# A change to a kernel

A Trainium2 kernel in raw Bass. Each change is traced through the code before it is run; then its result is given, and at the end why.

## The inputs

The reference program's inputs, by name, type and shape:

~~~text
x: float32 [64, 64, 256]
cond_256: float32 [64, 64]
L0_cond_norm_w: float32 [256, 64]
L0_cond_up_w: float32 [2048, 256]
L0_cond_down_w: float32 [256, 1024]
L1_cond_attn_gamma_w: float32 [256, 64]
L1_cond_attn_beta_w: float32 [256, 64]
L1_cond_W_q: float32 [256, 256]
L1_cond_W_k: float32 [256, 256]
L1_cond_W_v: float32 [256, 256]
L1_cond_W_o: float32 [256, 256]
L1_cond_attn_alpha_w: float32 [256, 64]
L1_cond_ffn_gamma_w: float32 [256, 64]
L1_cond_ffn_beta_w: float32 [256, 64]
L1_cond_gate_w: float32 [1024, 256]
L1_cond_hidden_w: float32 [1024, 256]
L1_cond_out_w: float32 [256, 1024]
L1_cond_out_b: float32 [256]
L1_cond_ffn_alpha_w: float32 [256, 64]
L2_cond_Wd: float32 [128, 256]
L2_cond_bd: float32 [128]
L2_cond_Wu: float32 [256, 128]
L2_cond_bu: float32 [256]
L2_cond_Wdd: float32 [32768, 64]
L2_cond_bdd: float32 [32768]
L2_cond_Wdu: float32 [32768, 64]
L2_cond_bdu: float32 [32768]
L3_cond_weight: float32 [256]
L3_cond_bias: float32 [256]
L3_cond_lin_w: float32 [256, 64]
L3_cond_lin_b: float32 [256]
~~~

## The kernel

This version passes the check below. Parts that the changes do not touch are left out, as marked.

~~~python
from contextlib import ExitStack
import numpy as np
import concourse.bass as bass
from concourse import mybir
F32 = mybir.dt.float32
F32R = mybir.dt.float32r
BF16 = mybir.dt.bfloat16
ALU = mybir.AluOpType
ACT = mybir.ActivationFunctionType
AX = mybir.AxisListType
P = 128
B, L, D = 64, 64, 256
TOKENS = B * L
HALVES = D // P
CB = 8
T = CB * L
CHUNKS = TOKENS // T
# ... lines 18 to 20 left out
COND = 64
GK = COND + 2
GCOLS = 1024
GSTAGES = 2 * BN * D // (2 * GCOLS)
GSTEPS = 2 * GSTAGES
HT = T // 2
HB = CB // 2
UNITS = 2 * CHUNKS
# ... lines 29 to 31 left out
def span(c, n):
    return slice(c * n, (c + 1) * n) if isinstance(c, int) else bass.ds(c * n, n)
# ... lines 34 to 36 left out
def over_second(tile, n):
    return tile.unsqueeze(1).broadcast_to([tile.shape[0], n, tile.shape[1]])
def build(nc, xT, condT, condW, vecs, mask, genW, upT, downT, qkvoT, ffT, outT, out):
    ctx = ExitStack()
    with ctx:
# ... lines 42 to 46 left out
        def sem(name):
            return ctx.enter_context(nc.semaphore(name))
        bank = [ctx.enter_context(nc.psum_tensor(f"bank{i}", [P, 512], F32)) for i in range(4)]
        score = ctx.enter_context(nc.psum_tensor("score", [P, 4, 512], F32))
# ... lines 51 to 54 left out
        vec = sb(ctx, "vec", [P, 6, HALVES])
        w2 = sb(ctx, "w2", [P, HALVES])
        ones = sb(ctx, "ones", [P, P])
        mean1 = sb(ctx, "mean1", [P, P])
        ident = sb(ctx, "ident", [P, P])
        eps6 = sb(ctx, "eps6", [P, 2])
        eps5 = sb(ctx, "eps5", [P, 2])
# ... lines 62 to 65 left out
        LIN_B, WEIGHT, BIAS, BU, OUT_B, BD = range(6)
# ... lines 67 to 69 left out
        gb = sb(ctx, "gb", [P, 2, GCOLS], BF16)
        identb = sb(ctx, "identb", [P, P], BF16)
        both = sb(ctx, "both", [P, 32], BF16)
# ... lines 73 to 313 left out
        def split_weights(act, dve, raw, hi, lo, columns, hi_sem, lo_sem, before=0):
# ... lines 315 to 336 left out
        norm0 = Norm(ctx, "norm", SCALE0, None, bank[4])
        norm_a = norm0.next_layer(GAMMA_A, BETA_A, bank[1][:])
        norm_f = norm_a.next_layer(GAMMA_F, BETA_F, bank[4])
        k0_hi = sb(ctx, "k0_hi", [P, 2048], F32R)
# ... lines 341 to 346 left out
        def place(name, shape, dt, offset):
            return nc.alloc_sbuf_tensor_at(name, shape, dt, offset=arena + offset)
        def over(tile, name, shape, dt, offset=0):
            return nc.alloc_sbuf_tensor_at(name, shape, dt, offset=home[tile.name] + offset)
        H_AT, UPHI_AT, UPLO_AT, Q_AT, TERN_AT, YS_AT, DIAG_AT, RS_AT, G_AT, MX_AT = (
            k * 4096 for k in (0, 8, 10, 12, 14, 15, 16, 17, 18, 19))
        END_AT = 79872
# ... lines 354 to 378 left out
        wu = (place("wu0", [P, CB, D], F32, UPHI_AT), place("wu1", [P, CB, D], F32, END_AT))
# ... lines 380 to 391 left out
        def layer0_attention():
            s = ExitStack()
            with s:
# ... lines 395 to 463 left out
                out_lo = place("out_lo", [P, 2048], F32R, DIAG_AT)
                out_in = sem("f_out_in")
                out_w = [a[:].rearrange("p (k n) -> p k n", k=8) for a in (out_hi, out_lo)]
                f_hi = over(raw_a, "f_hi", [P, 4, T], F32R)
                f_lo = over(raw_a, "f_lo", [P, 4, T], F32R, 8192)
                f_h = over(raw_b, "f_h", [P, 2, T], F32)
                f_g = over(raw_b, "f_g", [P, T], F32, 4096)
                f_ys = over(norm0.sq, "f_ys", [P, HALVES, T], F32, 2048)
                fh_ready, fl_ready = sem("f_wh"), sem("f_wl")
                f_gate, f_val, f_act, f_mult = sem("f_gate"), sem("f_val"), sem("f_act"), sem("f_mult")
                f_high, f_low, f_out, f_scaled, f_done = sem("f_high"), sem("f_low"), sem("f_out"), sem("f_scaled"), sem("f_done")
# ... lines 475 to 481 left out
                smax, m_split, m_turned, m_copied = sem("a_smax"), sem("a_msplit"), sem("a_mturned"), sem("a_mcopied")
                st_ready, sexp, p_hi, p_lo = sem("a_st"), sem("a_sexp"), sem("a_phi"), sem("a_plo")
# ... lines 484 to 502 stand in the diff
                          ("f", 5), ("f", 6), ("f", 7)]
                chain_of_unit = {(2 * c + 3 if kind == "f" else 2 * c - 2 if c > 2 else 1): j for j, (kind, c) in enumerate(chains)}
                def chain_index(kind, c):
                    return chains.index((kind, c))
                def ff_part(u):
                    return ((u - FF_LAG) // 2, (u - FF_LAG) % 2) if FF_LAG <= u < UNITS + FF_LAG else None
                def schedule_a(fill, engine_iter, close):
                    for u in range(FF_LAG):
                        fill(u, chain_of_unit.get(u), chain_of_unit.get(u + 1))
                    for u in range(FF_LAG, UNITS + FF_LAG):
                        engine_iter(u, u < UNITS, u + 1 < UNITS, 0 < u <= UNITS, chain_of_unit.get(u), chain_of_unit.get(u + 1), ff_part(u), last_part(u))
                    close()
                with nc.Block() as block:
                    @block.sync
                    def _(sp):
# ... lines 518 to 524 left out
                        def load(s, par, first):
# ... lines 526 to 529 left out
                            sp.dma_start(gb[0:6, par], gen_base[:, span(s, GCOLS)]).then_inc(gin_ready[par], 16)
# ... lines 531 to 542 left out
                        def place_v(u):
# ... lines 544 to 546 left out
                            for bp in range(2):
                                for hp in range(2):
                                    dst = vB[hp * L:(hp + 1) * L, u % 2].rearrange("p s (a e) h n -> p s a e h n", e=2)[:, :, :, bp, hp]
                                    src = vT[bp * L:(bp + 1) * L].rearrange("p s a (h n) -> p s a h n", h=2)[:, :, :, hp]
# ... lines 551 to 559 left out
                        for u in range(1, UNITS):
                            place_v(u)
                        sp.wait_ge(o_ready, UNITS * 2)
                        for c in range(2):
                            load_down(sp, c)
                        sp.wait_ge(ya_ready, UNITS)
                        for c in range(2):
                            load_up(sp, c)
# ... lines 568 to 574 stand in the diff
                            for h in range(HALVES):
                                sp.dma_start(out[h * P:(h + 1) * P, span(c, T)], o[:, c % 2, h]).then_inc(sent[c % 2], 16)
# ... lines 577 to 586 left out
                    def _(pool):
# ... lines 588 to 598 left out
                        def constants():
# ... lines 600 to 603 left out
                            for hp in range(2):
                                nc.gpsimd.memset(both[hp * L:(hp + 1) * L, hp * 16:(hp + 1) * 16], 1.0).then_inc(const_ready, 1)
                                pool.wait_ge(const_ready, 4 + hp)
                            nc.gpsimd.tensor_copy(identb[:], ident[:]).then_inc(const_ready, 1)
                            for n, first in enumerate(32 * g + part for g in range(4) for part in (0, 8)):
                                if n:
                                    pool.wait_ge(const_ready, 6 + n)
                                nc.gpsimd.affine_select(out=sel[:], in_=sel[:], compare_op=ALU.not_equal, fill=1.0, base=-first,
                                                        pattern=[[-1, 8], [0, L]], channel_multiplier=1).then_inc(const_ready, 1)
                        def rest(u, j):
                            pool.wait_ge(p_hi, u * 2 + j + 1)
                            if u == 0:
                                pool.wait_ge(norm0.xr_ready, CHUNKS + 2)
# ... lines 617 to 626 left out
                        def add_feed_forward(c, half):
                            for t in range(HALVES):
# ... lines 629 to 633 left out
                                nc.gpsimd.tensor_tensor(xs, xs, f_ys[:, t], ALU.add).then_inc(f_done, 1)
                        def norm_sum(j):
# ... lines 636 to 638 left out
                            nc.gpsimd.tensor_tensor(n_y0[:], sq2[:, 0], sq2[:, 1], ALU.add).then_inc(n_sum, 1)
                        def newton(j):
                            pool.wait_ge(n_root, j * 3 + 3)
                            nc.gpsimd.tensor_tensor(n_nt[:], n_mse[:], n_y0[:], ALU.mult).then_inc(n_newton, 1)
                            for step in (1, 2):
                                pool.wait_ge(n_newton, j * 4 + step)
                                nc.gpsimd.tensor_tensor(n_nt[:], n_nt[:], n_y0[:], ALU.mult).then_inc(n_newton, 1)
                            pool.wait_ge(n_newton, j * 4 + 3)
                            nc.gpsimd.tensor_tensor(n_nt[:], n_y15[:], n_nt[:], ALU.subtract).then_inc(n_newton, 1)
                        def scale_shift(j):
# ... lines 649 to 652 left out
                            nc.gpsimd.tensor_tensor(n4, n4, over_tokens(cv[:, gamma, :, span(c, CB)]), ALU.mult).then_inc(n_norm, 1)
                            pool.wait_ge(n_norm, j * 2 + 1)
                            nc.gpsimd.tensor_tensor(n4, n4, over_tokens(cv[:, beta, :, span(c, CB)]), ALU.add).then_inc(n_norm, 1)
                        def fill(u, j, j_next):
# ... lines 657 to 664 left out
                            else:
# ... lines 666 to 672 left out
                                if u == 1:
                                    newton(j)
                                    add_attention(0)
# ... lines 676 to 696 stand in the diff
                                o_part(u - 1)
                            if j is not None:
# ... lines 699 to 702 left out
                                rest(u, 0)
                            if j_next is not None:
# ... lines 705 to 714 stand in the diff
                        split_qkvo(None, pool, raw_a[:], qkvo_hi[:], k0_lo[:], wh_ready, wl_ready)
                        n.pool_newton(pool, k)
# ... lines 717 to 721 left out
                    def _(act):
# ... lines 723 to 727 left out
                        def generated(c, m):
# ... lines 729 to 735 left out
                            nc.scalar.activation(gout[:, m // 2 % 2, m % 2 * 512:(m % 2 + 1) * 512], gen_bank(c), ACT.Copy).then_inc(gen_act, 1)
                        def take_scales(c, again):
# ... lines 738 to 741 left out
                            nc.scalar.activation(r_sb, bank[6], ACT.Copy).then_inc(rs_ready, 1)
                            nc.scalar.activation(s_sb, bank[7], ACT.Copy).then_inc(rs_ready, 1)
                        def it0(c, par, what):
                            for m in range(MT):
# ... lines 746 to 754 left out
                                if m == 7 and early(c, 1):
                                    act.wait_ge(cv_dve, 3)
                                    for h_ in range(HALVES):
                                        nc.scalar.activation(cv[:, SHIFT3, h_], bank[7][:, 384 + h_ * B:384 + (h_ + 1) * B], ACT.Tanh,
                                                             bias=vec[:, LIN_B, h_:h_ + 1]).then_inc(tanh_ready, 1)
# ... lines 760 to 785 left out
                        def k_part(u):
# ... lines 787 to 791 left out
                            for hp in range(2):
                                nc.scalar.activation(kB[:, u % 2, 0, :, :, hp * L:(hp + 1) * L].rearrange("p t b k -> p (t b) k"),
                                                     r1[:].rearrange("p (b k) -> p b k", b=CB), ACT.Copy,
                                                     scale=parity[:, hp:hp + 1]).then_inc(k_hi, 1)
# ... lines 796 to 825 left out
                        def silu(c, m):
                            act.wait_ge(f_gate, c * 8 + m + 1)
                            if c * 8 + m == 0:
                                act.wait_ge(fl_ready, 12)
                            else:
                                act.wait_ge(f_mult, c * 8 + m)
                            nc.scalar.activation(f_g[:], bank[0][:], ACT.Silu).then_inc(f_act, 1)
# ... lines 833 to 877 left out
                        def fill(u, j, j_next):
# ... lines 879 to 898 left out
                            if j is not None:
# ... lines 900 to 912 left out
                            if j_next is not None:
                                square(j_next)
# ... lines 915 to 937 stand in the diff
                                relu(last[0])
                            if ff:
                                c, m = ff[0], ff[1] * 4
                                silu(c, m)
                            if j is not None:
# ... lines 943 to 945 left out
                            if ff:
                                high(c, m)
                                silu(c, m + 1)
# ... lines 949 to 958 stand in the diff
                            if before:
                                o_part(u - 1)
                            if ff:
                                silu(c, m + 2)
                            if ahead:
# ... lines 964 to 973 stand in the diff
                                high(c, m + 3)
                            if j is not None:
# ... lines 976 to 978 left out
                            if j_next is not None:
                                square(j_next)
# ... lines 981 to 996 stand in the diff
                        k_part(0)
                        act.wait_ge(r_psum, CHUNKS * 2 - 1)
                        act.wait_ge(q_ready, CHUNKS * 4 - 4)
                        nc.scalar.activation(r_sb, bank[0][:], ACT.Copy).then_inc(rs_ready, 1)
# ... lines 1001 to 1004 left out
                        nc.scalar.activation(s_sb, bank[3][:], ACT.Copy).then_inc(rs_ready, 1)
# ... lines 1006 to 1017 left out
                    def _(dve):
                        def gated(c, par, m):
                            dve.wait_ge(val_ready, c * 8 + m + 1)
                            dve.wait_ge(g_ready, c * 8 + m + 1)
                            nc.vector.tensor_tensor(h[:, par, m], bank[2 * (m % 2) + 1][:], g[:, m % 2], ALU.mult).then_inc(h_ready, 1)
                        def quantize_weights(n):
                            if n == 0:
                                dve.wait_ge(wmean, 1)
                                nc.vector.tensor_scalar(wscale[:, 1:2], bank[5][:, 0:1], 1.0 / FF, 1e-5, ALU.mult, ALU.max).then_inc(wq, 1)
                                dve.wait_ge(wq, 1)
                                nc.vector.reciprocal(wscale[:, 2:3], wscale[:, 1:2]).then_inc(wq, 1)
                                nc.vector.tensor_scalar(wscale[:, 3:4], wscale[:, 1:2], 1.0 / 127.0, None, ALU.mult).then_inc(wq, 1)
                            if n == 1:
                                dve.wait_ge(wq, 3)
                                nc.vector.tensor_scalar(wround, raw_b[:], wscale[:, 2:3], ROUND, ALU.mult, ALU.add).then_inc(wq, 1)
                            if n == 2:
                                dve.wait_ge(wq, 4)
                                nc.vector.tensor_scalar(wround, wround, -ROUND, 1.0, ALU.add, ALU.min).then_inc(wq, 1)
# ... lines 1036 to 1226 left out
                        def norm_scale(j):
# ... lines 1228 to 1230 left out
                            else:
                                dve.wait_ge(norm0.lo_ready, CHUNKS + 2)
                            nc.vector.tensor_tensor(n_n[:], x[:, :, span(chains[j][1], T)], over_second(n_nt[:], HALVES),
                                                    ALU.mult).then_inc(n_xr, 1)
                        def norm_low(j):
                            dve.wait_ge(n_hi, j + 1)
                            to = 0 if chains[j][0] == "a" else 1
                            nc.vector.tensor_tensor(norm0.lo[:, to], n_n[:], norm0.hi[:, to].bitcast(F32), ALU.subtract).then_inc(n_lo, 1)
# ... lines 1239 to 1245 left out
                        def fill(u, j, j_next):
# ... lines 1247 to 1269 left out
                                norm_low(0)
                            if u > 0:
                                leave(u - 1)
# ... lines 1273 to 1305 stand in the diff
                                leave_ff(*ff_part(u - 1))
                            if now and u > FF_LAG:
# ... lines 1308 to 1310 left out
                            if ff:
                                c, m = ff[0], ff[1] * 4
# ... lines 1313 to 1315 left out
                            if ff:
                                low(c, m)
# ... lines 1318 to 1334 stand in the diff
                                norm_scale(j)
                            if ahead:
                                k_part(u + 1)
# ... lines 1338 to 1358 stand in the diff
                                dve.wait_ge(f_out, n + 1)
                                dve.wait_ge(f_done, n - 1)
                                ys4, o4 = (a.rearrange("p (b k) -> p b k", b=CB) for a in (f_ys[:, t], bank[t][:]))
                                nc.vector.tensor_tensor(ys4, o4, over_tokens(cv[:, ALPHA_F, t, span(c, CB)]), ALU.mult).then_inc(f_scaled, 1)
                                dve.wait_ge(f_scaled, n + 1)
# ... lines 1364 to 1388 stand in the diff
                        token_scales(last, bank[0][:])
                        diagonal(last, 0)
# ... lines 1391 to 1409 left out
                    def _(pe):
                        def hidden(c, par, m):
# ... lines 1412 to 1417 left out
                            for off, done, to in ((FF, gate_ready, bank[2 * (m % 2)]), (0, val_ready, bank[2 * (m % 2) + 1])):
                                at = slice(off + m * P, off + (m + 1) * P)
                                for k in range(HALVES):
                                    mm = product(to[:], up_hi[k][:, at], up_lo[k][:, at], norm0.hi[:, par, k],
                                                 norm0.lo[:, par, k], k == 0, k == 1)
                                mm.then_inc(done, 1)
# ... lines 1424 to 1435 left out
                        def turn_max(c, again):
# ... lines 1437 to 1440 left out
                            for i in range(4):
                                mm = nc.tensor.transpose(bank[4][:, i * P:(i + 1) * P], mx[:, i * P:(i + 1) * P], ident[:])
# ... lines 1443 to 1452 left out
                        def down(c, pair, banks=(6, 7)):
                            pe.wait_ge(q_ready, c * 4 + pair - 3)
                            for k in (2 * pair, 2 * pair + 1):
                                for t in range(HALVES):
                                    mm = nc.tensor.matmul(bank[banks[t]][:], tern[:, k, t * P:(t + 1) * P], q[:, k],
# ... lines 1458 to 1486 left out
                        def project_feature(v, what_, to):
                            par, tokens = normed(v)
                            for t in range(HALVES):
                                at = slice(t * P, (t + 1) * P)
                                for k in range(HALVES):
                                    mm = product(to[:, span(t, HT)], w[0][:, k, what_, at], w[1][:, k, what_, at],
# ... lines 1493 to 1515 left out
                        def project_v(v):
                            pe.wait_ge(k_lo, v * 2 + 2)
                            par, tokens = normed(v)
                            for a in range(2):
                                at = slice(tokens.start + a * P, tokens.start + (a + 1) * P)
                                for k in range(HALVES):
                                    mm = product(r1[:, span(a, D)], norm0.hi[:, par, k, at], norm0.lo[:, par, k, at], w[0][:, k, 2],
# ... lines 1523 to 1545 left out
                        def turned_scores(u):
                            pe.wait_ge(m_copied, u + 1)
                            for i in range(4):
# ... lines 1549 to 1554 left out
                                for n, (pq, pk) in enumerate(((0, 0), (0, 1), (1, 0))):
                                    for e in range(2):
                                        b = pair * 2 + e
                                        for g in range(4):
                                            rows = slice(32 * g, 32 * g + 32)
                                            mm = nc.tensor.matmul(score[:, g, i * P + e * L:i * P + (e + 1) * L],
# ... lines 1561 to 1563 left out
                        def weigh(u, pair):
# ... lines 1565 to 1583 left out
                            for t in range(HALVES):
                                i = pair * 2 + t
                                for e in range(2):
                                    b = pair * 2 + e
                                    for n in range(3):
                                        for g in range(4):
                                            at = t * P + e * L
                                            nc.tensor.matmul(to[32 * g:32 * g + 32, at:at + L],
                                                             vB[:, u % 2, n // 2, b].rearrange("p h (d j) -> p (h d) j", j=8)[:, :, t * 4 + g],
                                                             (pT_lo if n == 1 else pT_hi)[:, g, i, e * L:(e + 1) * L], start=(n == 0), stop=(n == 2),
                                                             tile_position=(0, 32 * g))
                                for n in range(2):
                                    for g in range(4):
                                        at = 256 + t * P
                                        mm = nc.tensor.matmul(to[32 * g:32 * g + 32, at:at + P], both[:], (pT_lo if n else pT_hi)[:, g, i],
# ... lines 1599 to 1603 left out
                        def output(u):
# ... lines 1605 to 1611 left out
                            for t in range(HALVES):
                                at = slice(t * P, (t + 1) * P)
                                for k in range(HALVES):
                                    mm = product(r0[:, span(t, HT)], w[0][:, k, 3, at], w[1][:, k, 3, at], o_hi[:, k], o_lo[:, k], k == 0, k == 1)
# ... lines 1616 to 1623 left out
                        def gate_value(c, m):
# ... lines 1625 to 1634 left out
                            for off, done, to in ((0, f_gate, bank[0]), (FF, f_val, bank[1])):
                                at = slice(off + m * P, off + (m + 1) * P)
                                for k in range(HALVES):
                                    mm = product(to[:], ff_hi[k][:, at], ff_lo[k][:, at], norm0.hi[:, 1, k],
                                                 norm0.lo[:, 1, k], k == 0, k == 1)
                                mm.then_inc(done, 1)
                        def feed_output(c, half):
# ... lines 1642 to 1644 left out
                            for i in range(4):
                                pe.wait_ge(f_low, c * 8 + half * 4 + i + 1)
                                for t in range(HALVES):
                                    at = slice(t * P, (t + 1) * P)
                                    mm = product(bank[t][:], out_w[0][:, half * 4 + i, at], out_w[1][:, half * 4 + i, at], f_hi[:, i], f_lo[:, i],
                                                 i == 0, i == 3)
                                    if i == 3:
                                        mm.then_inc(f_out, 1)
                        def fill(u, j, j_next):
# ... lines 1654 to 1664 left out
                            if j is not None and u < 3:
# ... lines 1666 to 1670 left out
                        def down_last(c):
                            pe.wait_ge(wd_ready[c % 2], (c // 2 + 1) * 32)
                            pe.wait_ge(f_done, c * 4 + 4)
                            if c == 0:
                                pe.wait_ge(o_norm, UNITS * 2)
                            else:
                                pe.wait_ge(relu_ready, c)
                            for b in range(CB):
                                tokens = span(c * CB + b, L)
                                for k in range(HALVES):
# ... lines 1681 to 1710 stand in the diff
                            if j is not None and u > FF_LAG:
                                mean(j, u)
                            if last:
                                down_last(last[0])
                            if ff:
                                c, m = ff[0], ff[1] * 4
# ... lines 1717 to 1719 left out
                            if before:
                                weigh(u - 1, 0)
# ... lines 1722 to 1728 stand in the diff
                            if now:
                                turned_scores(u)
# ... lines 1731 to 1744 stand in the diff
                            if ahead:
# ... lines 1746 to 1768 stand in the diff
                        project_q(0)
                        pe.wait_ge(mx_ready, CHUNKS)
                        for i in range(4):
                            mm = nc.tensor.transpose(bank[0][:, i * P:(i + 1) * P], mx[:, i * P:(i + 1) * P], ident[:])
                        mm.then_inc(mxT_ready, 1)
# ... lines 1774 to 1820 left out
    for w, bias, base, mid in ((a["L2_cond_Wdd"].reshape(BN, D, COND).transpose(2, 1, 0), a["L2_cond_bdd"].reshape(BN, D).T, a["L2_cond_Wd"].T, None),
                               (a["L2_cond_Wdu"].reshape(D, BN, COND).transpose(2, 1, 0), a["L2_cond_bdu"].reshape(D, BN).T, a["L2_cond_Wu"].T, None)):
# ... lines 1823 to 1848 left out
~~~

## The check

Each version is built for the chip and then run in the instruction-level simulator with its race detector on. The run must end, and the outputs must be finite and agree with the reference within bounds. A version can fail by a data race, a semaphore race, a deadlock, NaN or inf, wrong values, a read of memory that it has not written, or a refusal by the build. The simulator fills memory that was never written with NaN and refuses most reads of bytes that still belong to an earlier tile. The race detector takes semaphore waits and drains, with what follows from them, as order. Queue order serves between TensorE's matmuls and transposes, except in the row-tile case below; on another engine it does not order a compute instruction's write after an earlier compute instruction's read, whatever the distance. It also counts as data races, when nothing orders them, two engines on one PSUM bank and 32-partition quadrant, reads included; two matmuls from different row tiles of one tiling mode into one bank and quadrant; and two Pool instructions in which different Q7 cores both read or both write the same 16 partitions, the cores being counted from each operand's start partition. A wait on an engine's compute instruction covers its earlier compute instructions. Most reads of SBUF or PSUM bytes last written under another tensor's name are refused, padding included.

## Change 1, to the kernel above

~~~diff
--- before.py
+++ after.py
@@ -484,19 +484,19 @@
                 o_rec, o_norm = sem("a_orec"), sem("a_onorm")
                 o_ready, oh_ready, ol_ready = sem("a_o"), sem("a_oh"), sem("a_ol")
                 ya_ready, ysca_ready, ya_done = sem("a_y"), sem("a_ysc"), sem("a_ydone")
-                z = over(norm0.hi, "z", [P, HALVES, T], F32)
-                zc = over(k0_hi, "zc", [P, 2, HALVES, T], F32)
-                zsq = over(norm0.lo, "zsq", [P, HALVES, T], F32)
+                xb = over(norm0.hi, "xb", [P, HALVES, T], F32)
+                zn = over(norm0.lo, "zn", [P, 4, D], F32)
                 o = over(k0_lo, "o", [P, 2, HALVES, T], F32)
-                l_mse, l_y0 = over(gb, "l_mse", [P, T], F32), over(gb, "l_y0", [P, T], F32, 2048)
-                l_y15, l_nt = over(norm0.rinv, "l_y15", [P, T], F32), over(norm0.rinv, "l_nt", [P, T], F32, 2048)
+                l_stats, l_mv = over(gb, "l_stats", [P, 4, 6], F32), over(gb, "l_mv", [P, 4, 2], F32, 128)
+                l_half, l_y0, l_a, l_r = (over(gb, n, [P, 4], F32, 256 + 64 * i) for i, n in enumerate(("l_half", "l_y0", "l_a", "l_r")))
                 narrow = place("narrow", [P, T], F32, G_AT)
-                zs = place("zs", [P, T], F32, G_AT + 2048)
-                down_ready, relu_ready, up_ready = sem("b_down"), sem("b_relu"), sem("b_up")
-                z_ready, zs_ready, mean_ready, zc_ready = sem("b_z"), sem("b_zs"), sem("b_mean"), sem("b_zc")
-                zsq_ready, var_ready, l_root, l_newton, zr_ready = sem("b_sq"), sem("b_var"), sem("b_root"), sem("b_newton"), sem("b_zr")
+                xb_ready, down_ready, relu_ready, ident_ready, up_ready = sem("b_xb"), sem("b_down"), sem("b_relu"), sem("b_ident"), sem("b_up")
+                stats_ready, var_ready, l_root, l_newton = sem("b_stats"), sem("b_var"), sem("b_root"), sem("b_newton")
+                zn_ready, turned_ready = sem("b_zn"), sem("b_turned")
                 out_ready = sem("b_o")
                 sent = [sem("b_sent0"), sem("b_sent1")]
+                def late_turn(u):
+                    return {UNITS + 2: 1, UNITS + 3: 3}.get(u)
                 def last_part(u):
                     return {UNITS + 1: (0, 1), UNITS + 2: (2, 3), UNITS + 3: (4, 5, 6)}.get(u)
                 chains = [("a", 2), ("f", 0), ("a", 3), ("f", 1), ("a", 4), ("f", 2), ("a", 5), ("f", 3), ("a", 6), ("f", 4), ("a", 7),
@@ -568,7 +568,7 @@
                         def load_next(c):
                             sp.wait_ge(down_ready, c - 1)
                             load_down(sp, c)
-                            sp.wait_ge(up_ready, c * 2 - 2)
+                            sp.wait_ge(up_ready, c * 4 - 4)
                             load_up(sp, c)
                         def send_out(c):
                             sp.wait_ge(out_ready, c * 2 + 2)
@@ -676,21 +676,9 @@
                                     scale_shift(j)
                             if u == 0:
                                 norm_sum(j_next)
-                        def newton_last(c):
-                            pool.wait_ge(l_root, c * 3 + 3)
-                            if c > 0:
-                                pool.wait_ge(zr_ready, c)
-                            nc.gpsimd.tensor_tensor(l_nt[:], l_mse[:], l_y0[:], ALU.mult).then_inc(l_newton, 1)
-                            for step in (1, 2):
-                                pool.wait_ge(l_newton, c * 4 + step)
-                                nc.gpsimd.tensor_tensor(l_nt[:], l_nt[:], l_y0[:], ALU.mult).then_inc(l_newton, 1)
-                            pool.wait_ge(l_newton, c * 4 + 3)
-                            nc.gpsimd.tensor_tensor(l_nt[:], l_y15[:], l_nt[:], ALU.subtract).then_inc(l_newton, 1)
                         def it(u, now, ahead, before, j, j_next, ff, last):
                             if ff_part(u - 1):
                                 add_feed_forward(*ff_part(u - 1))
-                            if last and last[0] > 0:
-                                newton_last(last[0] - 1)
                             if j is not None:
                                 newton(j)
                             if before:
@@ -705,10 +693,8 @@
                                 norm_sum(j_next)
                             if now:
                                 rest(u, 1)
-                            if last:
-                                newton_last(last[0])
                         def close():
-                            newton_last(CHUNKS - 3)
+                            pass
                         schedule(it0, pool.Fori)
                         n, k = norm_of(CHUNKS + 1)
                         pool.wait_ge(val_ready, CHUNKS * 8)
@@ -915,23 +901,22 @@
                         def relu(c):
                             act.wait_ge(down_ready, c + 1)
                             if c > 0:
-                                act.wait_ge(up_ready, c * 2)
+                                act.wait_ge(up_ready, c * 4)
                             nc.scalar.activation(narrow[:], bank[3][:], ACT.Relu, bias=vec[:, BD, 0:1]).then_inc(relu_ready, 1)
-                        def square_last(c):
-                            act.wait_ge(zc_ready, c + 1)
+                        def widen(c):
+                            act.wait_ge(f_done, c * 4 + 4)
                             if c > 0:
-                                act.wait_ge(var_ready, c)
-                            nc.scalar.activation(zsq[:], zc[:, c % 2], ACT.Square).then_inc(zsq_ready, 1)
+                                act.wait_ge(ident_ready, c)
+                            for t in range(HALVES):
+                                nc.scalar.activation(xb[:, t], x[:, t, span(c, T)], ACT.Identity, bias=vec[:, BU, t:t + 1]).then_inc(xb_ready, 1)
                         def root_last(c):
-                            act.wait_ge(var_ready, c + 1)
+                            act.wait_ge(var_ready, c * 4 + 4)
                             if c > 0:
-                                act.wait_ge(l_newton, c * 4)
-                            nc.scalar.activation(l_mse[:], bank[7], ACT.Identity, bias=eps5[:, 1:2], scale=0.5).then_inc(l_root, 1)
-                            act.wait_ge(l_root, c * 3 + 1)
-                            nc.scalar.activation(l_y0[:], l_mse[:], ACT.Abs_reciprocal_sqrt, scale=2.0).then_inc(l_root, 1)
-                            act.wait_ge(l_root, c * 3 + 2)
-                            nc.scalar.activation(l_y15[:], l_y0[:], ACT.Copy, scale=1.5).then_inc(l_root, 1)
+                                act.wait_ge(l_newton, c * 5)
+                            nc.scalar.activation(l_y0[:], l_mv[:, :, 1], ACT.Abs_reciprocal_sqrt, bias=eps5[:, 0:1]).then_inc(l_root, 1)
                         def it(u, now, ahead, before, j, j_next, ff, last):
+                            if last and last[0] == 0:
+                                widen(0)
                             if j is not None:
                                 read(j)
                             if last:
@@ -949,10 +934,12 @@
                             if now:
                                 exps(u, 0)
                                 exps(u, 1)
+                            if last:
+                                root_last(last[0])
                             if ff:
                                 high(c, m + 1)
                             if last:
-                                square_last(last[0])
+                                widen(last[1])
                                 relu(last[1])
                             if ahead:
                                 q_part(u + 1)
@@ -964,10 +951,10 @@
                                 k_part(u + 1)
                             if ff:
                                 high(c, m + 2)
+                            if ff:
+                                silu(c, m + 3)
                             if last:
-                                root_last(last[0])
-                            if ff:
-                                silu(c, m + 3)
+                                root_last(last[1])
                             if ahead:
                                 v_part(u + 1)
                             if ff:
@@ -981,16 +968,13 @@
                             if now:
                                 weights(u, 1)
                             if last:
-                                square_last(last[1])
+                                widen(last[1] + 1)
                             if last and len(last) > 2:
                                 relu(last[2])
-                            if last:
-                                root_last(last[1])
                         def close():
+                            root_last(CHUNKS - 2)
+                            widen(CHUNKS - 1)
                             relu(CHUNKS - 1)
-                            square_last(CHUNKS - 2)
-                            root_last(CHUNKS - 2)
-                            square_last(CHUNKS - 1)
                             root_last(CHUNKS - 1)
                         generated(CHUNKS - 1, 7)
                         q_part(0)
@@ -1273,33 +1257,40 @@
                                 split_feed_forward(u)
                             if j is not None:
                                 norm_scale(j)
-                        def widen(c):
-                            for t in range(HALVES):
-                                dve.wait_ge(up_ready, c * 2 + t + 1)
-                                if t == 0 and c > 0:
-                                    dve.wait_ge(zc_ready, c)
-                                nc.vector.scalar_tensor_tensor(out=z[:, t], in0=bank[4 + t], scalar=vec[:, BU, t:t + 1],
-                                                               in1=x[:, t, span(c, T)], op0=ALU.add, op1=ALU.add).then_inc(z_ready, 1)
-                            dve.wait_ge(z_ready, c * 2 + 2)
+                        def statistics(c):
+                            for i in range(4):
+                                dve.wait_ge(up_ready, c * 4 + i + 1)
+                                nc.vector.bn_stats(l_stats[:, i], bank[4 + i // 2][:, i % 2 * D:(i % 2 + 1) * D]).then_inc(stats_ready, 1)
+                            for i in range(4):
+                                dve.wait_ge(stats_ready, c * 4 + i + 1)
+                                nc.vector.bn_aggr(l_mv[:, i], l_stats[:, i]).then_inc(var_ready, 1)
+                        def newton_last(c):
+                            dve.wait_ge(var_ready, c * 4 + 4)
+                            nc.vector.tensor_scalar(l_half[:], l_mv[:, :, 1], 1e-5, 0.5, ALU.add, ALU.mult).then_inc(l_newton, 1)
+                            dve.wait_ge(l_newton, c * 5 + 1)
+                            dve.wait_ge(l_root, c + 1)
+                            nc.vector.tensor_tensor(l_a[:], l_half[:], l_y0[:], ALU.mult).then_inc(l_newton, 1)
+                            dve.wait_ge(l_newton, c * 5 + 2)
+                            nc.vector.tensor_tensor(l_a[:], l_a[:], l_y0[:], ALU.mult).then_inc(l_newton, 1)
+                            dve.wait_ge(l_newton, c * 5 + 3)
+                            nc.vector.tensor_scalar(l_a[:], l_a[:], -1.0, 1.5, ALU.mult, ALU.add).then_inc(l_newton, 1)
+                            dve.wait_ge(l_newton, c * 5 + 4)
+                            nc.vector.tensor_tensor(l_r[:], l_a[:], l_y0[:], ALU.mult).then_inc(l_newton, 1)
+                        def normalize_last(c):
+                            dve.wait_ge(l_newton, c * 5 + 5)
                             if c > 0:
-                                dve.wait_ge(mean_ready, c)
-                            nc.vector.tensor_tensor(zs[:], z[:, 0], z[:, 1], ALU.add).then_inc(zs_ready, 1)
-                        def center(c):
-                            dve.wait_ge(mean_ready, c + 1)
-                            if c >= 2:
-                                dve.wait_ge(out_ready, c * 2 - 2)
-                            nc.vector.tensor_tensor(zc[:, c % 2], z[:], over_second(bank[6], HALVES), ALU.subtract).then_inc(zc_ready, 1)
+                                dve.wait_ge(turned_ready, c * 4)
+                            for i in range(4):
+                                nc.vector.tensor_scalar(zn[:, i], bank[4 + i // 2][:, i % 2 * D:(i % 2 + 1) * D], l_mv[:, i, 0:1], l_r[:, i:i + 1],
+                                                        ALU.subtract, ALU.mult).then_inc(zn_ready, 1)
                         def finish_last(c):
-                            dve.wait_ge(l_newton, c * 4 + 4)
-                            dve.wait_ge(zsq_ready, c + 1)
-                            nc.vector.tensor_tensor(zc[:, c % 2], zc[:, c % 2], over_second(l_nt[:], HALVES), ALU.mult).then_inc(zr_ready, 1)
-                            dve.wait_ge(zr_ready, c + 1)
+                            dve.wait_ge(turned_ready, c * 4 + 4)
                             if c >= 2:
                                 dve.wait_ge(sent[c % 2], c // 2 * 32)
                             for t in range(HALVES):
                                 nc.vector.scalar_tensor_tensor(
                                     out=o[:, c % 2, t].rearrange("p (b k) -> p b k", b=CB),
-                                    in0=zc[:, c % 2, t].rearrange("p (b k) -> p b k", b=CB), scalar=w2[:, t:t + 1],
+                                    in0=bank[6 + t].rearrange("p (b k) -> p b k", b=CB), scalar=w2[:, t:t + 1],
                                     in1=over_tokens(cv[:, SHIFT3, t, span(c, CB)]), op0=ALU.mult, op1=ALU.add).then_inc(out_ready, 1)
                         def it(u, now, ahead, before, j, j_next, ff, last):
                             if ff_part(u - 1):
@@ -1318,17 +1309,18 @@
                             if last:
                                 if last[0] > 0:
                                     finish_last(last[0] - 1)
-                                widen(last[0])
+                                statistics(last[0])
                             if before:
                                 normalize(u - 1, 1)
                             if ff:
                                 gated_ff(c, m + 1)
                             if ahead:
                                 q_part(u + 1)
+                            if last:
+                                newton_last(last[0])
+                                normalize_last(last[0])
                             if ff:
                                 low(c, m + 1)
-                            if last:
-                                center(last[0])
                             if ff:
                                 gated_ff(c, m + 2)
                             if j is not None:
@@ -1338,21 +1330,21 @@
                             if ff:
                                 low(c, m + 2)
                             if last:
-                                widen(last[1])
+                                finish_last(last[0])
+                                statistics(last[1])
                             if ff:
                                 gated_ff(c, m + 3)
                             if before:
                                 leave(u - 1)
+                            if last:
+                                newton_last(last[1])
+                                normalize_last(last[1])
                             if ff:
                                 low(c, m + 3)
-                            if last:
-                                center(last[1])
                             if j is not None:
                                 norm_low(j)
                             if ahead:
                                 v_part(u + 1)
-                            if last:
-                                finish_last(last[0])
                         def leave_and_add(c, half):
                             for t in range(HALVES):
                                 n = c * 4 + half * 2 + t
@@ -1364,25 +1356,16 @@
                                 dve.wait_ge(f_done, n)
                                 xs = x[:, t, span(c, T)]
                                 nc.vector.tensor_tensor(xs, xs, f_ys[:, t], ALU.add).then_inc(f_done, 1)
-                        def newton_last(c):
-                            dve.wait_ge(l_root, c * 3 + 3)
-                            dve.wait_ge(zr_ready, c)
-                            nc.vector.tensor_tensor(l_nt[:], l_mse[:], l_y0[:], ALU.mult).then_inc(l_newton, 1)
-                            for step in (1, 2):
-                                dve.wait_ge(l_newton, c * 4 + step)
-                                nc.vector.tensor_tensor(l_nt[:], l_nt[:], l_y0[:], ALU.mult).then_inc(l_newton, 1)
-                            dve.wait_ge(l_newton, c * 4 + 3)
-                            nc.vector.tensor_tensor(l_nt[:], l_y15[:], l_nt[:], ALU.subtract).then_inc(l_newton, 1)
                         def close():
                             leave_and_add(CHUNKS - 1, 1)
-                            widen(CHUNKS - 2)
-                            center(CHUNKS - 2)
                             finish_last(CHUNKS - 3)
-                            widen(CHUNKS - 1)
-                            center(CHUNKS - 1)
+                            statistics(CHUNKS - 2)
                             newton_last(CHUNKS - 2)
+                            normalize_last(CHUNKS - 2)
                             finish_last(CHUNKS - 2)
+                            statistics(CHUNKS - 1)
                             newton_last(CHUNKS - 1)
+                            normalize_last(CHUNKS - 1)
                             finish_last(CHUNKS - 1)
                         last, (n, k) = CHUNKS - 1, norm_of(CHUNKS + 1)
                         maximum_rest()
@@ -1681,30 +1664,35 @@
                                     mm = nc.tensor.matmul(bank[3][:, span(b, L)], wd[:, c % 2, k, b], x[:, k, tokens],
                                                           start=(k == 0), stop=(k == 1))
                             mm.then_inc(down_ready, 1)
+                        def widen(c):
+                            pe.wait_ge(xb_ready, c * 2 + 2)
+                            if c == 0:
+                                pe.wait_ge(sexp, UNITS * 2)
+                            else:
+                                pe.wait_ge(zn_ready, c * 4)
+                            for i in range(4):
+                                for t in range(HALVES):
+                                    at = slice(i % 2 * D + t * P, i % 2 * D + (t + 1) * P)
+                                    mm = nc.tensor.matmul(bank[4 + i // 2][:, at], xb[:, t, span(i, P)], ident[:],
+                                                          start=(i % 2 == 0 and t == 0), stop=False, skip_group_check=True)
+                            mm.then_inc(ident_ready, 1)
                         def up_last(c):
                             pe.wait_ge(wu_ready[c % 2], (c // 2 + 1) * 32)
                             pe.wait_ge(relu_ready, c + 1)
-                            if c == 0:
-                                pe.wait_ge(sexp, UNITS * 2)
-                            else:
-                                pe.wait_ge(z_ready, c * 2)
-                            for t in range(HALVES):
-                                for b in range(CB):
-                                    mm = nc.tensor.matmul(bank[4 + t][:, span(b, L)], wu[c % 2][:, b, t * P:(t + 1) * P], narrow[:, span(b, L)],
-                                                          start=True, stop=True)
-                                mm.then_inc(up_ready, 1)
-                        def mean_last(c):
-                            pe.wait_ge(zs_ready, c + 1)
+                            for b in range(CB):
+                                i, e = b // 2, b % 2
+                                mm = nc.tensor.matmul(bank[4 + i // 2][e * L:(e + 1) * L, i % 2 * D:(i % 2 + 1) * D], narrow[:, span(b, L)], wu[c % 2][:, b],
+                                                      start=False, stop=True, skip_group_check=True, tile_position=(0, e * L))
+                                if e == 1:
+                                    mm.then_inc(up_ready, 1)
+                        def turn_back(c):
                             if c > 0:
-                                pe.wait_ge(zc_ready, c)
-                            nc.tensor.matmul(bank[6], mean1[:], zs[:], start=True, stop=True).then_inc(mean_ready, 1)
-                        def variance_last(c):
-                            pe.wait_ge(zsq_ready, c + 1)
-                            if c > 0:
-                                pe.wait_ge(l_root, c * 3 - 2)
-                            for k in range(HALVES):
-                                mm = nc.tensor.matmul(bank[7], mean1[:], zsq[:, k], start=(k == 0), stop=(k == 1))
-                            mm.then_inc(var_ready, 1)
+                                pe.wait_ge(out_ready, c * 2)
+                            for i in range(4):
+                                pe.wait_ge(zn_ready, c * 4 + i + 1)
+                                for t in range(HALVES):
+                                    mm = nc.tensor.transpose(bank[6 + t][:, span(i, P)], zn[:, i, t * P:(t + 1) * P], ident[:])
+                                mm.then_inc(turned_ready, 1)
                         def it(u, now, ahead, before, j, j_next, ff, last):
                             if now and u > FF_LAG:
                                 scores(u)
@@ -1722,7 +1710,10 @@
                                 weigh(u - 1, 1)
                             if now:
                                 spread_max(u)
+                            if late_turn(u) is not None:
+                                turn_back(late_turn(u))
                             if last:
+                                widen(last[0])
                                 up_last(last[0])
                             if ff:
                                 gate_value(c, m + 1)
@@ -1731,14 +1722,14 @@
                             if ahead:
                                 project_q(u + 1)
                             if last:
-                                mean_last(last[0])
                                 down_last(last[1])
                             if ff:
                                 gate_value(c, m + 2)
                             if ahead:
                                 project_k(u + 1)
                             if last:
-                                variance_last(last[0])
+                                turn_back(last[0])
+                                widen(last[1])
                                 up_last(last[1])
                             if ff:
                                 gate_value(c, m + 3)
@@ -1746,23 +1737,20 @@
                                 project_v(u + 1)
                             if before:
                                 output(u - 1)
-                            if last:
-                                mean_last(last[1])
                             if last and len(last) > 2:
                                 down_last(last[2])
                             if ff:
                                 feed_output(*ff)
-                            if last:
-                                variance_last(last[1])
                             if last and len(last) > 2:
+                                turn_back(last[1])
+                                widen(last[2])
                                 up_last(last[2])
                         def close():
                             down_last(CHUNKS - 1)
-                            mean_last(CHUNKS - 2)
+                            widen(CHUNKS - 1)
                             up_last(CHUNKS - 1)
-                            variance_last(CHUNKS - 2)
-                            mean_last(CHUNKS - 1)
-                            variance_last(CHUNKS - 1)
+                            turn_back(CHUNKS - 2)
+                            turn_back(CHUNKS - 1)
                         last = CHUNKS
                         pe.wait_ge(h_ready, CHUNKS * 8)
                         pe.wait_ge(wl_ready, 2)
~~~

### Trace

1. Hunks in order.
- Names: `z/zc/zsq/zs` go. `xb` lies over `norm0.hi`, `zn` over `norm0.lo`, and `l_stats, l_mv, l_half, l_y0, l_a, l_r` over `gb`. New semaphores and `late_turn` appear.
- SP: `load_next` waits `up_ready` at c*4-4.
- Pool: `newton_last` is removed, so `close` is empty.
- ACT: `relu` waits c*4; `widen` writes `xb`; `root_last` is one instruction; calls move.
- DVE: `statistics`, `newton_last`, `normalize_last` and a new `finish_last` use banks 4, 5 (read), then 6, 7 (read).
- PE: `widen` and `up_last` write banks 4, 5 token-major; `turn_back` writes banks 6, 7; `mean_last/variance_last` go.

2. Overlay sizes. `l_stats` takes 4*6*4 = 96 bytes, below offset 128. `l_mv` takes 32 bytes at 128..160. The four small tiles take 16 bytes each at 256, 320, 384 and 448. Nothing overlaps. `xb` and `zn` are 4096 bytes each, the same size as the `z` and `zsq` they replace at the same homes. The feed-forward reads `norm0.hi[:, 1, k]`, the other parity, so `xb` in parity 0 leaves it alone.

3. Are the accumulation flags in `widen` right? `start=(i % 2 == 0 and t == 0)` with 128 output partitions. For i=0, t=0 the bits of bank 4 are cleared in all four quadrants and columns 0..128 are written. Then t=1 (128..256) and i=1 (256..512) find clear bits and overwrite. Bank 5 repeats this at i=2. `up_last` then has `start=False` and adds on set bits: the Trainium skill says a matmul without `first_mm` accumulates where the bit is set. The flags give x + bias + up.

4. Shapes. In `widen`, stationary `xb[:, t, span(i, P)]` is 128 features by 128 tokens, and `ident` moves, giving [token, feature]. In `up_last`, stationary `narrow[:, span(b, L)]` is 128x64 and moving `wu[c % 2][:, b]` is 128x256, into partitions e*64..e*64+64 with `tile_position=(0, e * L)`. The column tile equals the output start partition, and both use row tile 0, so no row-tile conflict arises. Chunk token b*64+k lands on partition e*64+k of block i = b//2, which matches `span(i, P)`.

5. Is bank 4 free of TensorE while DVE reads it? TensorE runs b = 0..7:
- b=0,1 (i=0): bank 4, columns 0..256; after b=1, `if e == 1: mm.then_inc(up_ready, 1)`, giving c*4+1.
- b=2,3 (i=1): bank 4, columns 256..512, partitions 0..64 then 64..128; then c*4+2.
- b=4,5 and 6,7: bank 5, the two halves in turn.

DVE at i=0 executes `dve.wait_ge(up_ready, c * 4 + i + 1)`, which for c=0 is 1, then `bn_stats(l_stats[:, 0], bank[4][:, 0:256])` over all 128 partitions. The b=2 and b=3 matmuls sit after the increment on the TensorE queue, and no TensorE wait stands between b=1 and b=2. So nothing orders the bank 4 read against those bank 4 writes. The disjoint columns do not help: the skill's PSUM page states that guarding goes by bank × quadrant, not by address. b=2 touches quadrants 0 and 1 of bank 4 and b=3 quadrants 2 and 3, all of which the read covers.

6. Can an earlier wait hide this? For c=0, `statistics(0)` follows DVE work of the iteration, none of which is printed as a wait on a later `up_ready` value. A DVE wait on some TensorE instruction after b=3 would have to precede it. `finish_last(last[0] - 1)` precedes it when c=2, waiting `turned_ready` 8; by `late_turn`, `turn_back(1)` is issued before `widen(2)`, hence before these matmuls. In `close`, `statistics(CHUNKS - 1)` follows `finish_last(6)`, which waits `turned_ready` 28; `turn_back(6)` comes after `up_last(7)`, so c=7 is ordered. For c=6, `finish_last(5)` waits on `turn_back(5)`, issued before `widen(6)`, so c=6 is exposed. For c=1, `finish_last(0)` waits 4 from `turn_back(0)`, before `widen(1)`; exposed as well. The pair recurs at i=2 for bank 5: wait c*4+3, then a read of bank 5 while b=6,7 write it.

7. Remaining order on banks 4 and 5. `widen(c)` waits `zn_ready` c*4, after all four `normalize_last` reads. At c=0, `sexp` UNITS*2 covers the old score readers. `normalize_last` follows `var_ready`, itself behind all four `up_ready` values. Only the statistics reads are open.

8. Deadlock walk. ACT at u=17 runs widen 0, relu 0, root 0, widen 1, relu 1, root 1, widen 2. TensorE runs down 0, widen 0, up 0, down 1, turn 0, widen 1, up 1; DVE runs stats 0, newton 0, normalize 0, finish 0, stats 1, newton 1, normalize 1. `root_last(0)` needs `var_ready` 4 from stats 0, and newton's second op needs `l_root` 1. At u=18, `turn_back(1)` comes before `widen(2)`, with `finish_last(1)` behind it. In `close`, up 7 needs relu 7 and normalize 6, both earlier on their queues; then turn 6 and turn 7 follow. No cycle shows.

9. Small tiles. `l_newton` counts five per chunk, and each dependent DVE op waits for its predecessor. `root_last(c)` waits `l_newton` c*5 before rewriting `l_y0`. `l_mv` is rewritten only after `up_ready` of c+1, which follows `zn_ready` 4(c+1). `zn` is rewritten after `turned_ready` c*4, and `turn_back` waits `out_ready` c*2 before rewriting banks 6, 7. Each semaphore is incremented by one engine, so no wait can be met by a different engine's increment.

10. Legality. `bn_stats` takes 256 PSUM elements into six values, and each VectorE instruction reads one tensor from PSUM with pointer scalars in SBUF. The values written to `eps5` are set in lines left out. No refusal is visible.

11. Weighing. The sync, flags and arithmetic otherwise hold. The per-block `up_ready` releases a VectorE read of a bank half while TensorE's next matmuls into the same bank are unordered with it, first at c=0. That stands on every schedule for a detector that counts bank and quadrant. The forecast is a data race, a PSUM bank conflict between `bn_stats` and `up_last`.

Verdict before the run: it fails with a data race (chance of passing: 5 in 100).

### Result

The version failed with a data race.

~~~text
PsumBankConflict: PSUM bank conflict (core 0): DVE READ(score) and the earlier PE WRITE(score) both use PSUM bank 4, partitions 0-31, and nothing orders them: the earlier instruction is PE instruction #8288 and engine DVE is only synchronized with PE instructions through #8287.
Prior Instruction I-13591 :  PE Matmult out=[dt.float32@score_set+256:[[2048, 64], [1, 256]]] in=[dt.float32@wu0_56_set+512:[[2048, 128], [1, 256]], dt.float32@narrow_257_set+128:[[512, 128], [1, 64]]] start_tensor_calc=False stop_tensor_calc=True tile_size=(128, 64) tile_position=(0, 0) 
Current Instruction I-4436 : DVE BNStats wait:S[b_up]>=1 out=[dt.float32@l_stats_251_set:[[24, 128], [1, 6]]] in=[dt.float32@score_set:[[2048, 128], [1, 256]]]  update:S[b_stats]++1
~~~

## Trying a fix

Steps 5 and 6 found this fault. `BNStats` waits `b_up` at 1, so it is ordered through #8287, block 0's last matmul; #8288 is b=2 (`narrow` offset 128, columns from 256). Each bank's first statistics read must await that bank's second count.

~~~diff
--- before.py
+++ after.py
@@ -1260,5 +1260,5 @@
                         def statistics(c):
                             for i in range(4):
-                                dve.wait_ge(up_ready, c * 4 + i + 1)
+                                dve.wait_ge(up_ready, c * 4 + i // 2 * 2 + 2)
                                 nc.vector.bn_stats(l_stats[:, i], bank[4 + i // 2][:, i % 2 * D:(i % 2 + 1) * D]).then_inc(stats_ready, 1)
                             for i in range(4):
~~~

The waits become c*4+2 for both reads of bank 4 and c*4+4 for both of bank 5, so every matmul of `up_last` in the bank has completed. The next writes there, in `widen(c + 1)`, wait for `zn_ready`. No new cycle arises: `up_last` waits for nothing between its blocks, and no count changes. The remaining risk is a fault that this early stop hid, in the overlays, the token-major accumulation or the values of left-out lines. Chance of passing: 86 in 100.

The patched version passed the check.

The run confirms that the bank conflict is gone and that no fault hid behind it in the simulator; the patched version was not run on a chip. The patch cures the fault. It gives up one overlap per bank: the statistics of a bank's first block no longer run beside the matmuls of its second. The same line also mends bank 5, which the message did not reach. No other printed place needs mending.

## Why change 1 failed

The deciding rule is in the message and on the PSUM page of the Trainium skill: two engines on one bank and quadrant need an order, disjoint columns included. Before the change each of banks 4 and 5 held one feature half. The old `up_last` counted `up_ready` once per bank, after all eight matmuls into it, and the old `widen` waited for that count before reading. By that page, a chip where the accesses overlap in time raises `PSUM_COLLISION` and colliding reads mostly return wrong data.

The trace in hindsight. The forecast before the run was right, and step 5 decided it. Step 6 leaned on iteration lines partly left out. Step 9 says "Each semaphore is incremented by one engine", which is true of the semaphores that step names but false in general: Pool's `add_feed_forward` and DVE's `leave_and_add` both increment `f_done`, on which the new ACT `widen` waits. That did not cause the failure. The pass of the patched version settles in the simulator the deadlock walk of step 8, the small tiles of step 9 and the build question of step 10.

To carry over. When a change packs several separately signalled blocks into one PSUM bank, check that each access by another engine is ordered with every TensorE write to the same bank and quadrant, not just with the writes to its own block's columns. Either side may do the waiting: the reader for the later writes, as in the patch, or those writes for the reader.
